# A change to a kernel

A Trainium2 kernel in raw Bass. Each change is traced through the code before it is run; then its result is given, and at the end why.

## The inputs

From the reference program:

~~~python
kernel_name = 'mk_perceiver_d2_seqx_r2_c9a521'
~~~

The reference program's inputs, by name, type and shape:

~~~text
x: float32 [8, 64, 512]
ctx_1024: float32 [8, 512, 512]
mask_BxS2_ik0: int32 [8, 512]
L0_xattn_ln_gamma: float32 [512]
L0_xattn_ln_beta: float32 [512]
L0_xattn_w_q: float32 [512, 1024]
L0_xattn_w_kv: float32 [512, 2048]
L0_xattn_w_out: float32 [1024, 512]
L0_xattn_b_out: float32 [512]
L0_xattn_gate: float32 [1]
L0_attn_Wq: float32 [512, 512]
L0_attn_Wk: float32 [512, 512]
L0_attn_Wv: float32 [512, 512]
L0_attn_Wo: float32 [512, 512]
L0_attn_W_gamma: float32 [16]
L0_attn_b_gamma: float32 [16]
L0_attn_W_lambda: float32 [16]
L0_attn_b_lambda: float32 [16]
L0_ffn_positions: int32 [512]
L0_ffn_theta: float32 [32]
L0_ffn_gamma1: float32 [512]
L0_ffn_gamma2: float32 [512]
L0_ffn_q_w: float32 [512, 1024]
L0_ffn_q_b: float32 [1024]
L0_ffn_k_w: float32 [512, 1024]
L0_ffn_k_b: float32 [1024]
L0_ffn_v_w: float32 [512, 1024]
L0_ffn_v_b: float32 [1024]
L0_ffn_o_w: float32 [1024, 512]
L0_ffn_o_b: float32 [512]
L0_ffn_router_w: float32 [512, 31]
L0_ffn_router_b: float32 [31]
L0_ffn_sh_w1: float32 [512, 512]
L0_ffn_sh_b1: float32 [512]
L0_ffn_sh_w2: float32 [512, 512]
L0_ffn_sh_b2: float32 [512]
L0_ffn_re_w1: float32 [31, 512, 512]
L0_ffn_re_b1: float32 [31, 512]
L0_ffn_re_w2: float32 [31, 512, 512]
L0_ffn_re_b2: float32 [31, 512]
L1_xattn_Wq: float32 [512, 512]
L1_xattn_bq: float32 [512]
L1_xattn_Wk: float32 [512, 512]
L1_xattn_bk: float32 [512]
L1_xattn_Wv: float32 [512, 512]
L1_xattn_bv: float32 [512]
L1_xattn_Wo: float32 [512, 512]
L1_xattn_bo: float32 [512]
L1_attn_Wq: float32 [512, 512]
L1_attn_Wk: float32 [512, 512]
L1_attn_Wv: float32 [512, 512]
L1_attn_Wo: float32 [512, 512]
L1_attn_Wig: float32 [512, 4]
L1_attn_big: float32 [4]
L1_attn_Wfg: float32 [512, 4]
L1_attn_bfg: float32 [4]
L1_attn_norm_w: float32 [4, 128]
L1_attn_Wdown: float32 [512, 512]
L1_ffn_gate_w: float32 [512, 16]
L1_ffn_gate_b: float32 [16]
L1_ffn_w1: float32 [16, 512, 704]
L1_ffn_b1: float32 [16, 704]
L1_ffn_w3: float32 [16, 512, 704]
L1_ffn_b3: float32 [16, 704]
L1_ffn_w2: float32 [16, 704, 512]
L1_ffn_b2: float32 [16, 512]
L1_ffn_sw1: float32 [512, 1408]
L1_ffn_sb1: float32 [1408]
L1_ffn_sw3: float32 [512, 1408]
L1_ffn_sb3: float32 [1408]
L1_ffn_sw2: float32 [1408, 512]
L1_ffn_sb2: float32 [512]
~~~

## The kernel

This version passes the check below. Parts that the changes do not touch are left out, as marked.

~~~python
from contextlib import ExitStack
import concourse.bass as bass
from concourse import mybir
import numpy as np
P = 128
F32 = mybir.dt.float32
F32R = mybir.dt.float32r
I32 = mybir.dt.int32
U32 = mybir.dt.uint32
ALU = mybir.AluOpType
ACT = mybir.ActivationFunctionType
AX_X = mybir.AxisListType.X
NSEQ, SEQ, DIM, CTX = 8, 64, 512, 512
TOK = NSEQ * SEQ
NT = TOK // P
KT = DIM // P
# ... lines 17 to 29 left out
NW = 8
# ... lines 31 to 48 left out
        self.sem, self.n = sem, 0
    def up(self, by=1):
        self.n += by
        return by
class Shared:
    def __init__(self, sem, total, base=0):
        self.sem, self.total, self.base = sem, total, base
    def at(self, n):
        return self.base + n
    def then(self, total):
        return Shared(self.sem, total, self.base + self.total)
def build_program(nc, A, out_dram):
# ... lines 61 to 63 left out
    def sem(name):
        return ctx.enter_context(nc.semaphore(name))
    x = sbuf("x_tok", [P, NT, DIM])
    xn = sbuf("xn_tok", [P, NT, DIM])
# ... lines 68 to 83 left out
    ARENA = 23424
    EXPERTS_END = ARENA - 4 * DIM - 3 * KT * CTX
    arena = sbuf("arena", [P, ARENA])
    banks = [ctx.enter_context(nc.psum_tensor(f"bank{i}", [P, 512], F32)) for i in range(8)]
# ... lines 88 to 102 left out
    def row(name, j=0, n=None):
        a, w = ROWS[name]
        return rows[:, a + j:a + j + (w if n is None else n)]
# ... lines 106 to 109 left out
    def blocks(ap, n):
        return ap.rearrange("p (a b) -> p a b", a=n)
# ... lines 112 to 128 left out
    vec, sca, gps = Tally(sem("vector_own")), Tally(sem("scalar_own")), Tally(sem("gpsimd_own"))
# ... lines 130 to 161 left out
    weights, _filled = {}, [0] * NW
    for _use, _slot, _name, _chunk in LOADS:
        _filled[_slot] += 16
        weights[_use] = Weight(_slot, _name, _chunk, _filled[_slot])
    def load_weight(sp, use):
        w = weights[use]
        sp.dma_start(wslot[w.slot], w.source).then_inc(w.landed, 16)
# ... lines 169 to 172 left out
    def project_tokens(pe, out, lhs, w, j0, n, k0=0, start=True, stop=True):
        for k in range(KT):
            s = pe.matmul(out, lhs(k0 + k), w[:, k, j0:j0 + n], start=(start and k == 0), stop=(stop and k == KT - 1))
        return s
# ... lines 177 to 210 left out
    root_asked, root_done = sem("root_asked"), sem("root_done")
    asked_v, taken_a = Tally(root_asked), Tally(root_asked)
    def root_scalar(act, ap):
        taken_a.up()
        act.wait_ge(root_asked, taken_a.n)
        act.activation(ap, ap, ACT.Sqrt).then_inc(root_done, 1)
    def stat(slot, i):
        return norm_small[:, slot, i, :]
    def layer_statistics(dve, src, slot, i):
        st = stat(slot, i)
        dve.bn_stats(st[:, 0:6], src[:, i, :]).then_inc(vec.sem, vec.up())
        dve.wait_ge(vec.sem, vec.n)
        dve.bn_aggr(st[:, 6:8], st[:, 0:6]).then_inc(vec.sem, vec.up())
        dve.wait_ge(vec.sem, vec.n)
        dve.tensor_scalar(st[:, 8:9], st[:, 7:8], EPS_LN, None, ALU.add).then_inc(root_asked, asked_v.up())
        return asked_v.n
    def layer_scale(dve, src, dst, slot, i, root):
        st = stat(slot, i)
        dve.wait_ge(root_done, root)
        dve.reciprocal(st[:, 8:9], st[:, 8:9]).then_inc(vec.sem, vec.up())
        dve.wait_ge(vec.sem, vec.n)
        return dve.tensor_scalar(dst[:, i, :], src[:, i, :], st[:, 6:7], st[:, 8:9], ALU.subtract, ALU.mult)
    def layer_norm_vector(dve, src, dst, slot, i):
# ... lines 234 to 251 stand in the diff
    out_turned, xnT_a = sem("out_turned"), sem("xnT_a")
    TURN, TURN_IN1 = (1, 2, 3, 5, 6), 4
    def turn_tile(pe, src, i):
# ... lines 255 to 275 stand in the diff
    def output_vector(dve, use, finish, normalise):
        for i in range(NT):
            output_tile_vector(dve, use, i, banks[i % 3], finish, normalise)
    def output_tile_vector(dve, use, i, bank, finish, normalise):
        dve.wait_ge(out_mm, NT * use + i + 1)
        finish(i, bank).then_inc(out_read, 1)
        dve.wait_ge(out_read, NT * use + i + 1)
        normalise(i).then_inc(out_normed, 1)
    def output_scalar(act, use, roots):
        for i in range(NT + 1):
            if i < NT:
                roots(i)
            if i:
                turned_scalar(act, TURN[use], i - 1)
    def turned_scalar(act, turn, i):
        act.wait_ge(out_turned, NT * (turn - 1) + i + 1)
        act.copy(xnT[:, :, i * P:(i + 1) * P], blocks(banks[4 + i][:, :], KT)).then_inc(xnT_a, 1)
    def wait_xnT(e, turn, i=NT - 1):
        e.wait_ge(xnT_a, NT * (turn - 1) + i + 1)
    def finish_plain(dve):
        return lambda i, bank: dve.tensor_tensor(x[:, i, :], bank[:, :], x[:, i, :], ALU.add)
    ctx_in = sem("ctx_in")
    class CrossAttention:
        def __init__(self, layer, head_dim, scale, masked, with_bias, ctx_base, before=None):
# ... lines 300 to 305 left out
            L = Layout(SPLIT_ARENA)
# ... lines 307 to 309 left out
            if layer == 1:
                assert L.at <= EXPERTS_END
                L = Layout(EXPERTS_END)
            self.ctxT = L(KT, CTX)
            self.kT, self.v = [L(KT, CTX), kT1], [L(CTX // P, DIM), v1]
            self.prob = [L(CTX) for _ in range(2)] if masked else [xn[:, i, :] for i in range(2)]
            self.keep = [L(CTX) for _ in range(2)] if masked else []
            self.probT = [blocks(xn[:, i, :], CTX // P) for i in range(2, 4)]
# ... lines 318 to 333 left out
            self.place = {p: i for i, p in enumerate(self.through)}
# ... lines 335 to 353 left out
            def shared(name, total):
                return before.shared[name].then(total) if before else Shared(sem("cross_" + name), total)
# ... lines 356 to 371 left out
        def wait_split_source(self, e, s):
# ... lines 373 to 376 left out
            else:
                w = weights[f"x{self.layer}_{s[1]}{s[2] if self.parts > 1 else ''}"]
                e.wait_ge(w.landed, w.value)
# ... lines 380 to 388 left out
        def split_scalar(self, act, s):
            high, _, src = self.split_tensors(s)
            self.wait_split_source(act, s)
            act.copy(high, src).then_inc(self.high.sem, 1)
        def split_vector(self, dve, s):
            high, low, src = self.split_tensors(s)
            dve.wait_ge(self.high.sem, self.high.at(self.split_no[s]))
            dve.tensor_tensor(low, src, high, ALU.subtract).then_inc(self.low.sem, 1)
# ... lines 397 to 421 left out
        def kv_out(self, e, c, g, bank):
            e.wait_ge(self.kv_mm.sem, self.kv_mm.at(2 * KT * c + g + 1))
            if g < KT:
                if c >= 2:
                    e.wait_ge(self.scored.sem, self.scored.at((c - 1) * self.quads))
# ... lines 427 to 430 left out
        def kv_scalar(self, act, c, g, bank=None):
# ... lines 432 to 434 left out
            dst = self.kv_out(act, c, g, bank)
            if g < KT and self.with_bias:
                act.wait_ge(cols_in, 16)
                act.activation(dst, bank[:, :], ACT.Identity, bias=col("bk", g)).then_inc(self.kv_a.sem, 1)
            else:
                act.copy(dst, bank[:, :]).then_inc(self.kv_a.sem, 1)
        def kv_vector(self, dve, c, g):
            if self.evac[c, g][0] != "v":
                return
            dst = self.kv_out(dve, c, g, self.kv_bank(c, g))
            dve.tensor_copy(dst, self.kv_bank(c, g)[:, :]).then_inc(self.kv_v.sem, 1)
        def queries_tensor(self, pe, tiles):
            for m in tiles:
                bank = self.bank_free(pe, self.place["q", m])
                w = weights[f"x{self.layer}_q{m // KT if self.parts > 1 else ''}"]
                pe.wait_ge(w.landed, w.value)
                project_into(pe, bank[:, :], w.view, (m % KT) * P, P, lambda k: xnT[:, k, :]).then_inc(self.q_mm.sem, 1)
# ... lines 452 to 459 left out
        def blocks_gpsimd(self, pool):
# ... lines 461 to 463 left out
            for n, (c, u) in enumerate(self.units):
                pool.wait_ge(self.q_a.sem, self.q_a.at(u + 1))
                if n >= 2:
                    pool.wait_ge(self.scored.sem, self.scored.at(n - 1))
# ... lines 468 to 474 left out
        def scores_tensor(self, pe, n):
# ... lines 476 to 481 left out
            half = P // 2
# ... lines 483 to 497 left out
            last.then_inc(self.scored.sem, 1)
        def softmax_vector(self, dve, n):
            c, u = self.units[n]
            dve.wait_ge(self.scored.sem, self.scored.at(n + 1))
            for s in range(2):
                k = 2 * n + s
                bank, st, pr = banks[3 + s], self.stat[:, k % 4, :], self.prob[s]
                if self.masked:
                    dve.wait_ge(self.mask_made, c + 1)
                    if n >= 1:
                        dve.wait_ge(self.turned.sem, self.turned.at(k - 1))
                    dve.tensor_tensor_reduce(out=pr, in0=bank[:, :], in1=self.keep[c % 2], scale=1.0, scalar=-3.0e38,
                                             op0=ALU.add, op1=ALU.max, accum_out=st[:, 0:1]).then_inc(vec.sem, vec.up())
                else:
                    dve.reduce_max(st[:, 0:1], bank[:, :], AX_X).then_inc(vec.sem, vec.up())
                dve.wait_ge(vec.sem, vec.n)
                dve.tensor_scalar(st[:, 1:2], st[:, 0:1], -self.scale, None, ALU.mult).then_inc(self.topped.sem, 1)
            for s in range(2):
                k = 2 * n + s
                st, pr = self.stat[:, k % 4, :], self.prob[s]
                dve.wait_ge(self.exped.sem, self.exped.at(k + 1))
                dve.reciprocal(st[:, 3:4], st[:, 2:3]).then_inc(vec.sem, vec.up())
                dve.wait_ge(vec.sem, vec.n)
                dve.tensor_scalar(pr, pr, st[:, 3:4], None, ALU.mult).then_inc(self.normed.sem, 1)
        def softmax_scalar(self, act, n):
            for s in range(2):
                k = 2 * n + s
                st, pr = self.stat[:, k % 4, :], self.prob[s]
                source = pr if self.masked else banks[3 + s][:, :]
                act.wait_ge(self.topped.sem, self.topped.at(k + 1))
                if n >= 1:
                    act.wait_ge(self.turned.sem, self.turned.at(k - 1))
                act.activation(pr, source, ACT.Exp, bias=st[:, 1:2], scale=self.scale,
                               accum_out=st[:, 2:3]).then_inc(self.exped.sem, 1)
        def turn_tensor(self, pe, n):
            for s in range(2):
# ... lines 534 to 539 left out
                last.then_inc(self.turned.sem, 1)
        def turn_scalar(self, act, n):
            for s in range(2):
                act.wait_ge(self.turned.sem, self.turned.at(2 * n + s + 1))
                if n >= 1:
                    act.wait_ge(self.valued.sem, self.valued.at(n))
                act.copy(self.probT[s], blocks(banks[5 + s][:, :], CTX // P)).then_inc(self.probT_a.sem, 1)
# ... lines 547 to 646 left out
    x0.stat = small_layout()(4, 8)
    x1.stat = small_layout()(4, 8)
# ... lines 649 to 671 left out
    def cross0_scalar(act):
# ... lines 673 to 685 left out
        act.activation(tanh_gate, row("gate"), ACT.Tanh).then_inc(gate_a, 1)
        output_scalar(act, 0, lambda i: layer_norm_scalar(act, 0, i))
    def cross0_vector(dve):
        for s in x0.split_order[0:3 * KT]:
            x0.split_vector(dve, s)
        roots = []
        for i in range(NT):
            dve.wait_ge(x_in[i], 16)
            roots.append(layer_statistics(dve, x, 0, i))
        for i in range(NT):
            layer_scale(dve, x, xn, 0, i, roots[i]).then_inc(vec.sem, vec.up())
        dve.wait_ge(vec.sem, vec.n)
        roots = [layer_statistics(dve, xn, 1, i) for i in range(NT)]
        for i in range(NT):
            layer_scale(dve, xn, xn, 1, i, roots[i]).then_inc(first_normed, 1)
# ... lines 701 to 708 left out
        def finish_gated(i, bank):
            dve.wait_ge(rows_in, 16)
            dve.tensor_tensor(xn[:, i, :], bank[:, :], row("b_out"), ALU.add).then_inc(vec.sem, vec.up())
            dve.wait_ge(vec.sem, vec.n)
            dve.wait_ge(gate_a, 1)
            return dve.scalar_tensor_tensor(out=x[:, i, :], in0=xn[:, i, :], scalar=tanh_gate, in1=x[:, i, :],
                                            op0=ALU.mult, op1=ALU.add)
        output_vector(dve, 0, finish_gated, lambda i: layer_norm_vector(dve, x, xn, 0, i))
    def cross0_tensor(pe):
# ... lines 718 to 720 left out
        for i in range(NT):
            pe.wait_ge(first_normed, i + 1)
            for k in range(KT):
                s = pe.transpose(banks[4 + k][:, i * P:(i + 1) * P], xn[:, i, k * P:(k + 1) * P], ident[:, :])
# ... lines 725 to 728 left out
        pe.wait_ge(x0.out_v.sem, x0.out_v.at(len(x0.units)))
        output_tensor(pe, 0, x0.qT, ["x0_o0", "x0_o1"], xn)
    LIN_UNITS = [(i, j) for i in range(NT) for j in range(4)]
# ... lines 732 to 738 stand in the diff
    L = Layout()
    lin_qT, lin_vT, k_tok, yT = L(KT, TOK), L(KT, TOK), L(NT, DIM), L(KT, TOK)
    ksq = L(NT, DIM)
    decay = [L(KT, P) for _ in range(4)]
    L(3 * SEQ)
    decay += [L(KT, P) for _ in range(4)]
# ... lines 745 to 755 left out
    def linear_tensor(pe):
        w = weights["lin_k"]
        pe.wait_ge(w.landed, w.value)
        for i in range(NT):
            if i == NT - 1:
                turn_last(pe, 0, xn)
            wait_xnT(pe, TURN[0], i)
            project_tokens(pe, banks[LIN_K[i]][:, :], lambda k, i=i: xnT[:, k, i * P:(i + 1) * P], w.view, 0,
                           DIM).then_inc(lin_mm.sem, 1)
        for g, name in ((1, "lin_q"), (2, "lin_v")):
            w = weights[name]
            pe.wait_ge(w.landed, w.value)
            for m in range(KT):
                if g == 2:
                    pe.wait_ge(lin_v.sem, lin_v.at(NT))
                project_into(pe, banks[(4 * g + m) % 8][:, :], w.view, m * P, P, lambda k: xnT[:, k, :]).then_inc(lin_mm.sem, 1)
        pe.wait_ge(lin_a.sem, lin_a.at(1))
# ... lines 773 to 783 stand in the diff
            s.then_inc(lin_scored.sem, 1)
        def outcome(i):
            pe.wait_ge(lin_decayed.sem, lin_decayed.at(4 * i + 4))
            if i == 0:
                pe.wait_ge(lin_pool.sem, lin_pool.at(2))
            if i >= 2:
                pe.wait_ge(lin_out, i - 1)
            for hm in range(KT):
                for j in range(4):
                    r, h = 32 * j, 4 * hm + j
                    s = pe.matmul(banks[6 + i % 2][r:r + 32, hm * P:(hm + 1) * P], k_tok[:, i, 32 * h:32 * h + 32],
                                  decay[(4 * i + j) % 8][:, hm, :], start=True, stop=True)
            s.then_inc(lin_valued.sem, 1)
        for t in range(LN):
            i, j = LIN_UNITS[t]
# ... lines 799 to 801 left out
            if t >= 2:
                pe.wait_ge(lin_logged, t - 1)
            for hm in range(KT):
                c = i * HEADS + 4 * hm + j
# ... lines 806 to 818 stand in the diff
            dve.tensor_copy(k_tok[:, i, :], banks[LIN_K[i]][:, :]).then_inc(lin_v.sem, 1)
        dve.wait_ge(lin_pool.sem, lin_pool.at(1))
        dve.tensor_reduce(lg["n2"], by_head(ksq), AX_X, ALU.add).then_inc(gate_v.sem, 1)
# ... lines 822 to 831 left out
        s3 = blocks(lg["sum"], NT)
        for z, w, b in (("zg", "W_gamma", "b_gamma"), ("zl", "W_lambda", "b_lambda")):
            d3 = blocks(lg[z], NT)
            dve.tensor_tensor(d3, s3, over_middle(row(w), NT), ALU.mult).then_inc(vec.sem, vec.up())
            dve.wait_ge(vec.sem, vec.n)
            dve.scalar_tensor_tensor(out=d3, in0=d3, scalar=1.0 / 32, in1=over_middle(row(b), NT), op0=ALU.mult,
# ... lines 838 to 847 left out
        dve.tensor_scalar(lg["one_rho"], lg["one_rho"], -1.0, 1.0, ALU.mult, ALU.add).then_inc(lin_v.sem, 1)
        dve.wait_ge(lin_cum, 1)
        dve.tensor_copy(lg["minus_L"], banks[4][:, 0:G]).then_inc(vec.sem, vec.up())
# ... lines 851 to 863 stand in the diff
                if t >= 8:
# ... lines 865 to 875 stand in the diff
        for m in range(KT):
            act.wait_ge(lin_mm.sem, lin_mm.at(NT + m + 1))
            act.copy(lin_qT[:, m, :], banks[4 + m][:, :]).then_inc(lin_a.sem, 1)
# ... lines 879 to 886 left out
        def outcome(i):
            act.wait_ge(lin_valued.sem, lin_valued.at(i + 1))
            act.copy(yT[:, :, i * P:(i + 1) * P], blocks(banks[6 + i % 2][:, :], KT)).then_inc(lin_out, 1)
# ... lines 890 to 896 stand in the diff
            layer_norm_scalar(act, 0, i)
            rms_norm_scalar(act, i)
        output_scalar(act, 1, roots)
    def linear_gpsimd(pool):
# ... lines 901 to 905 left out
        for t in range(LN):
            i, j = LIN_UNITS[t]
            if t >= 4:
                pool.wait_ge(lin_logged, t - 3)
            pool.tensor_tensor(less[t % 4], over_middle(mask_ji[:, :], KT), over_last(blocks(lg["minus_L"], NT)[:, i, j::4], P),
# ... lines 911 to 913 left out
    self_scored, self_topped, self_exped = lin_scored.then(NT), Shared(sem("topped"), LN), lin_exped.then(LN)
    self_masked, self_inverse, self_normed = Shared(sem("masked"), LN), Shared(sem("inverse"), LN), sem("self_normed")
    self_turned, self_prob = Shared(sem("turned"), LN), Shared(sem("prob"), LN)
    self_valued, self_out = lin_valued.then(LN // 2), Shared(sem("out"), LN // 2)
    L = Layout()
# ... lines 919 to 924 stand in the diff
    pos, turns = L(SEQ), L(SEQ)
    self_oT = L(8, TOK)
    S = small_layout()
# ... lines 928 to 934 stand in the diff
        for n, waits in (("q1", (x0.low.sem, x0.low.at(x0.weight_split("k", 1)))), ("q2", (x0.low.sem, x0.low.at(x0.weight_split("v", 1)))),
                         ("k1", (out_mm, NT)), ("k2", (out_mm, NT)),
                         ("v0", (lin_mm.sem, lin_mm.at(NT))), ("v1", (lin_mm.sem, lin_mm.at(NT + KT))), ("o0", (lin_mm.sem, lin_mm.at(NT + 2 * KT))),
# ... lines 938 to 944 stand in the diff
            i, half = divmod(g, 2)
            w = weights[f"self_v{half}"]
            pe.wait_ge(w.landed, w.value)
            if g == 2:
                pe.wait_ge(self_a.sem, self_a.at(2 + 8 + ROPE_BANK.index(VALUE_BANK[g]) + 1))
            elif g > 2:
                pe.wait_ge(self_a.sem, self_a.at(4 * KT + g))
            project_tokens(pe, banks[VALUE_BANK[g]][:, :], lambda k, i=i: xnT[:, k, i * P:(i + 1) * P], w.view, 0,
                           DIM).then_inc(self_mm.sem, 1)
        wait_xnT(pe, TURN[1], 0)
        for g in VALUES_FIRST:
            values(g)
        turn_last(pe, 1, xn)
        wait_xnT(pe, TURN[1])
        n = 0
        for wa, wb in (("self_q1", "self_q2"), ("self_k1", "self_k2")):
            for m in range(KT):
                for name in (wa, wb):
                    w = weights[name]
                    pe.wait_ge(w.landed, w.value)
                    if n >= 6:
                        pe.wait_ge(self_a.sem, self_a.at(n - 5))
                    project_into(pe, banks[ROPE_BANK[n % 8]][:, :], w.view, m * P, P,
                                 lambda k: xnT[:, k, :]).then_inc(self_mm.sem, 1)
                    n += 1
        for g in VALUES_THEN:
            values(g)
        def scores(i):
            if i == 0:
                pe.wait_ge(rope_v, 8 * 2)
            else:
                pe.wait_ge(self_masked.sem, self_masked.at(4 * i))
            for hm in range(KT):
                for half, (qq, kk) in enumerate(((q1, k1), (q2, k2))):
                    for j in range(4):
                        r = 32 * j
                        s = pe.matmul(banks[j][:, hm * P:(hm + 1) * P], qq[r:r + 32, hm, i * P:(i + 1) * P],
                                      kk[r:r + 32, hm, i * P:(i + 1) * P], start=(half == 0), stop=(half == 1))
            s.then_inc(self_scored.sem, 1)
# ... lines 984 to 990 left out
        def outcome(pair):
            i = pair // 2
            if pair % 2 == 0:
                pe.wait_ge(self_a.sem, self_a.at(4 * KT + 2 * (i + 1)))
            if pair >= 1:
                pe.wait_ge(self_out.sem, self_out.at(pair))
            pe.wait_ge(self_prob.sem, self_prob.at(2 * pair + 2))
            for hm in range(KT):
                for half in range(2):
                    h, m = 4 * hm + 2 * (pair % 2) + half, 2 * pair + half
# ... lines 1001 to 1006 stand in the diff
            if t in VALUES_AT:
                values(VALUES_AT[t])
            if 2 <= t < LN + 2:
# ... lines 1010 to 1017 stand in the diff
        C1 = float(np.float32(6.28125))
        C2 = float(np.frombuffer((np.frombuffer(np.float32(2 * np.pi - C1).tobytes(), np.uint32)
                                  & np.uint32(0xFFFFF000)).tobytes(), np.float32)[0])
# ... lines 1021 to 1026 left out
        for dst, shift in ((sin, 0.0), (cos, PI / 2)):
# ... lines 1028 to 1033 left out
            src = ang
            for c in (C1, C2, C3):
                dve.wait_ge(vec.sem, vec.n)
                dve.scalar_tensor_tensor(out=dst, in0=turns, scalar=-c, in1=src, op0=ALU.mult,
                                         op1=ALU.add).then_inc(vec.sem, vec.up())
                src = dst
            dve.wait_ge(vec.sem, vec.n)
            if shift:
                dve.tensor_scalar(dst, dst, shift, None, ALU.add).then_inc(vec.sem, vec.up())
                dve.wait_ge(vec.sem, vec.n)
            dve.tensor_scalar(dst, dst, PI, -PI, ALU.min, ALU.max).then_inc(rope_angle, 1)
        ta = rope_tmp[0]
        for n in range(2 * KT):
            m, (o1, o2) = n % KT, ((q1, q2), (k1, k2))[n // KT]
            dve.wait_ge(self_a.sem, self_a.at(2 + 2 * n + 2))
            dve.wait_ge(rope_sin, 2)
            dve.tensor_tensor(by_seq(o1[:, m, :]), by_seq(ta), rope_cos, ALU.mult)
            dve.tensor_tensor(by_seq(o2[:, m, :]), by_seq(ta), rope_sn, ALU.mult).then_inc(vec.sem, vec.up())
            dve.wait_ge(vec.sem, vec.n)
            dve.wait_ge(rope_p.sem, rope_p.at(2 * n + 1))
# ... lines 1054 to 1060 stand in the diff
                if t >= 4:
                    dve.wait_ge(self_turned.sem, self_turned.at(t - 3))
                dve.tensor_tensor(pr, blocks(banks[t % 4][:, :], KT), over_middle(mask_ij[:, :], KT),
                                  ALU.add).then_inc(self_masked.sem, 1)
                dve.wait_ge(self_masked.sem, self_masked.at(t + 1))
                dve.tensor_reduce(self_mx[:, u, :], pr, AX_X, ALU.max).then_inc(vec.sem, vec.up())
                dve.wait_ge(vec.sem, vec.n)
                dve.tensor_scalar(self_mx[:, u, :], self_mx[:, u, :], -SELF_SCALE, None, ALU.mult).then_inc(self_topped.sem, 1)
            if 1 <= t <= LN:
# ... lines 1070 to 1087 stand in the diff
            act.activation(ap, ap, ACT.Sin).then_inc(rope_sin, 1)
        def values(g):
            i, half = divmod(g, 2)
            act.wait_ge(self_mm.sem, self_mm.at(g + 1 if g < 2 else 4 * KT + g + 1))
            act.copy(v_tok[:, i, half * DIM:(half + 1) * DIM], banks[VALUE_BANK[g]][:, :]).then_inc(self_a.sem, 1)
        for g in VALUES_FIRST:
            values(g)
        ta, tb = rope_tmp[0:2]
        for n in range(2 * KT):
# ... lines 1097 to 1100 left out
            act.wait_ge(cols_in, 16)
            act.activation(ta, banks[ROPE_BANK[(2 * n) % 8]][:, :], ACT.Identity, bias=col(ba, m)).then_inc(self_a.sem, 1)
            act.wait_ge(self_mm.sem, self_mm.at(2 + 2 * n + 2))
# ... lines 1104 to 1110 stand in the diff
                for hm in range(KT):
                    s = act.activation(pr[:, hm, :], pr[:, hm, :], ACT.Exp, bias=self_mx[:, u, hm:hm + 1],
                                       scale=SELF_SCALE, accum_out=self_sm[:, u, hm:hm + 1])
# ... lines 1114 to 1126 stand in the diff
        for n in range(2 * KT):
            pool.wait_ge(self_a.sem, self_a.at(2 + 2 * n + 2))
            pool.wait_ge(rope_sin, 2)
# ... lines 1130 to 1133 left out
        for m in range(LN):
# ... lines 1135 to 1138 left out
    moe_sems = {n: sem("moe_" + n) for n in (
        "routed", "shifted", "exped", "gates", "ranked", "slots", "counted", "over", "turned", "gatesT", "bias_mm",
# ... lines 1141 to 1145 left out
    class Experts:
        def __init__(self, layer, n, chosen, hidden_tiles, last_first, L, S, before=None):
# ... lines 1148 to 1162 left out
            self.gather = [arena[:, ARENA - (i + 1) * DIM:ARENA - i * DIM] for i in range(4)]
            self.totals = {"routed": 1, "shifted": 1, "exped": 1, "gates": 1, "ranked": 1, "slots": 2, "counted": 1,
                           "over": 1, "turned": 1, "gatesT": 1, "bias_mm": NT, "bias_v": NT,
# ... lines 1166 to 1170 left out
            self.s = {k: Shared(moe_sems[k], self.totals[k], base[k]) for k in self.totals}
# ... lines 1172 to 1184 left out
        def route_tile(self, pe, i, name, bank):
            w, n = weights[name], self.n
            pe.wait_ge(w.landed, w.value)
            return project_tokens(pe, bank[:, i * n:(i + 1) * n], lambda k: xnT[:, k, i * P:(i + 1) * P], w.view, 0, n)
# ... lines 1189 to 1227 left out
        def place_tensor(self, pe, rank_bank, count_bank, turn_bank):
# ... lines 1229 to 1241 left out
            s.then_inc(self.raised("turned"), 1)
# ... lines 1243 to 1274 left out
        def place_scalar(self, act, turn_bank):
            self.wait(act, "turned", 1)
# ... lines 1277 to 1338 left out
        def rows_vector(self, dve, ex):
# ... lines 1340 to 1342 left out
            dve.tensor_copy(self.tokT[ex % 2], blocks(banks[ex % 2][:, :], KT)).then_inc(self.raised("tok_v"), 1)
        def down_tensor(self, pe, ex, w2):
            if ex >= 2:
                self.wait(pe, "out_a", ex - 1)
            pe.wait_ge(w2.landed, w2.value)
# ... lines 1348 to 1368 left out
        def combine_gpsimd(self, pool):
            self.wait(pool, "slots", 2)
            self.wait_stored(pool)
            for j in range(NT * self.chosen):
                i, k = divmod(j, self.chosen)
                buf, landed, _ = self.back_buffer(j)
# ... lines 1375 to 1378 left out
                pool.indirect_dma_start(
                    out=buf, out_offset=None, in_=expert_out[self.layer],
                    in_offset=bass.IndirectOffsetOnAxis(ap=self.first_at[:, i, k:k + 1], axis=0)).then_inc(landed, 16)
        def combine_vector(self, dve, i):
            for k in range(self.chosen):
                j = i * self.chosen + k
                buf, landed, value = self.back_buffer(j)
                dve.wait_ge(landed, value)
# ... lines 1387 to 1489 left out
        def rest_vector(self, dve, activate=None):
            r = self.r
            self.rest_begin(dve)
            for ex in range(self.n):
                for c in range(3):
# ... lines 1495 to 1497 left out
                    dve.tensor_copy(self.tokT_long[:, :, c * P:(c + 1) * P],
                                    blocks(banks[0][:, :], KT)).then_inc(r["v"], 1)
# ... lines 1500 to 1535 left out
    sh_mm, sh_a = Shared(sem("sh_mm"), KT + NT), Shared(sem("sh_a"), KT)
    sh_v, sh_pool = Shared(sem("sh_v"), NT), Shared(sem("sh_pool"), NT)
    x1_normed = sem("in1_normed")
    L = Layout()
# ... lines 1540 to 1549 left out
    def plain_tensor(pe, g):
        m, bank = g % KT, banks[g % KT]
        if g < KT:
            project_into(pe, bank[:, :], weights["x1_k"].view, m * P, P, lambda k: x1.ctxT[:, k, :]).then_inc(x1.kv_mm.sem, 1)
# ... lines 1554 to 1556 left out
    def experts0_sync(sp):
        for name, waits in (("sh_w1", (self_mm.sem, self_mm.at(17))), ("sh_w2", (self_mm.sem, self_mm.at(18))), ("router", (self_mm.sem, self_mm.at(23))),
                            ("e0_w1", (self_mm.sem, self_mm.at(24))), ("e0_w2", (out_mm, 3 * NT)), ("x1_k", (self_mm.sem, self_mm.at(9))),
# ... lines 1560 to 1562 left out
        sp.wait_ge(out_mm, 3 * NT)
        x1.load_context(sp, 0)
        sp.wait_ge(out_normed, 3 * NT)
        sp.dma_start(token_rows.rearrange("(i p) d -> p i d", p=P), an[:, :, :]).then_inc(moe0.raised("rows_out"), 16)
        sp.dma_start(moe0.b2[0:E0, :], A["L0_ffn_re_b2"]).then_inc(b2_in, 16)
        moe0.list_sync(sp)
        def load_rest(e, ex, landed):
            for j in (1, 2):
                e.dma_start(wslot[j - 1], A[f"L0_ffn_re_w{j}"][ex]).then_inc(landed, 16)
        def rest(e):
            moe0.rest_sync(e, load_rest)
            e.wait_ge(moe0.r["mm"], moe0.down_mm(E0 - 1, 2))
            for name in ("x1_k", "x1_v"):
                e.dma_start(wslot[weights[name].slot], weights[name].source).then_inc(moe0.r["w_in"], 16)
        for ex in range(1, E0):
# ... lines 1578 to 1581 left out
            if ex == 1:
                sp.wait_ge(out_mm, 3 * NT)
# ... lines 1584 to 1597 left out
    def experts0_tensor(pe):
        w1 = weights["sh_w1"]
        def half_tile(m, half):
            pe.wait_ge(w1.landed, w1.value)
            c = half * TOK // 2
            return project_into(pe, banks[m][:, c:c + TOK // 2], w1.view, m * P, P, lambda k: xnT[:, k, c:c + TOK // 2])
        for i in range(NT - 1):
            wait_xnT(pe, TURN[2], i)
# ... lines 1606 to 1609 left out
        wait_xnT(pe, TURN[2])
# ... lines 1611 to 1613 left out
        for m in SH_ORDER[2:]:
            project_into(pe, banks[m][:, :], w1.view, m * P, P, lambda k: xnT[:, k, :]).then_inc(sh_mm.sem, 1)
        pe.wait_ge(weights["x1_k"].landed, weights["x1_k"].value)
# ... lines 1617 to 1622 left out
        pe.wait_ge(w.landed, w.value)
# ... lines 1624 to 1630 left out
        pe.wait_ge(weights["x1_v"].landed, weights["x1_v"].value)
# ... lines 1632 to 1639 left out
        for ex in range(E0):
            w1 = weights[f"e{ex}_w1"]
            pe.wait_ge(w1.landed, w1.value)
# ... lines 1643 to 1659 left out
    def experts0_vector(dve):
# ... lines 1661 to 1684 left out
        for i in range(NT):
            moe0.combine_vector(dve, i)
            layer_norm_vector(dve, x, xn, 0, i).then_inc(x1_normed, 1)
    def gelu0(act, ex, m, h, bank):
        return act.activation(h, bank, ACT.Gelu, bias=col("re_b1", HT0 * ex + m))
# ... lines 1690 to 1731 left out
    def experts0_gpsimd(pool):
        for i in range(NT):
            pool.wait_ge(out_normed, 2 * NT + i + 1)
            pool.tensor_tensor(xn[:, i, :], xn[:, i, :], an[:, i, :], ALU.add).then_inc(gps.sem, gps.up())
            pool.wait_ge(gps.sem, gps.n)
            pool.tensor_tensor(x[:, i, :], xn[:, i, :], x[:, i, :], ALU.add).then_inc(gps.sem, gps.up())
            pool.wait_ge(gps.sem, gps.n)
            pool.tensor_tensor(x[:, i, :], x[:, i, :], row("sh_b2"), ALU.add).then_inc(sh_pool.sem, 1)
# ... lines 1740 to 1757 left out
    def cross1_vector(dve):
        x1.attend_vector(dve)
        def finish_bias(i, bank):
            dve.tensor_tensor(xn[:, i, :], bank[:, :], row("bo"), ALU.add).then_inc(vec.sem, vec.up())
# ... lines 1762 to 1775 left out
    ls_exped, ls_floor, ls_weighted, ls_inverse = self_exped.then(NT), sem("ls_floor"), lin_decayed.then(NT), self_inverse.then(NT)
# ... lines 1777 to 1779 left out
    NH, SOFT_CAP = 4, 15.0
    L = Layout()
# ... lines 1782 to 1796 left out
    def lstm_tensor(pe):
        def gates(i):
            w = weights["lstm_ifg"]
            pe.wait_ge(w.landed, w.value)
            wait_xnT(pe, TURN[3], i)
# ... lines 1802 to 1805 left out
        pe.wait_ge(w.landed, w.value)
        project_tokens(pe, banks[1][:, :], lambda k: xnT[:, k, 0:P], w.view, 0, DIM).then_inc(ls_mm.sem, 1)
# ... lines 1808 to 1810 left out
        pe.wait_ge(w.landed, w.value)
        for m in range(KT):
            project_into(pe, banks[LS_Q[m]][:, :], w.view, m * P, P, lambda k: xnT[:, k, :]).then_inc(ls_mm.sem, 1)
# ... lines 1814 to 1817 left out
        pe.wait_ge(w.landed, w.value)
        for m in range(KT):
            if m >= 2:
                pe.wait_ge(ls_a.sem, ls_a.at(m - 1))
            project_into(pe, banks[LS_K[m]][:, :], w.view, m * P, P, lambda k: xnT[:, k, :]).then_inc(ls_mm.sem, 1)
        def project_tile(name, i, at):
            w = weights[name]
            pe.wait_ge(w.landed, w.value)
# ... lines 1826 to 1884 left out
    def lstm_vector(dve):
        dve.wait_ge(ls_mm.sem, ls_mm.at(2))
        dve.wait_ge(rows_in, 16)
        dve.tensor_tensor(ifg, blocks(banks[3][:, 0:8 * NT], NT), over_middle(row("b_ifg"), NT), ALU.add).then_inc(ls_gate_v.sem, 1)
# ... lines 1889 to 1897 left out
        roots = {}
        def centre(i):
            st = head_rstd[:, i * NH:(i + 1) * NH]
            dve.wait_ge(root_done, roots[i])
            dve.reciprocal(st, st).then_inc(vec.sem, vec.up())
# ... lines 1903 to 1907 left out
        for t in range(NT + 2):
# ... lines 1909 to 1928 left out
            if t < NT:
                i = t
                dve.wait_ge(ls_spread.sem, ls_spread.at(i + 1))
                dve.tensor_tensor(ls_D[i % 2], blocks(banks[i % 2][:, :], NH), mask_h, ALU.add).then_inc(ls_masked.sem, 1)
# ... lines 1933 to 1940 left out
            if 2 <= t:
# ... lines 1942 to 1956 left out
                dve.tensor_scalar(head_rstd[:, i * NH:(i + 1) * NH], head_mv[:, i * NH:(i + 1) * NH, 1], 1e-6, None,
                                  ALU.add).then_inc(root_asked, asked_v.up())
# ... lines 1959 to 1963 left out
    def lstm_scalar(act):
# ... lines 1965 to 1985 left out
        for t in range(NT + 2):
# ... lines 1987 to 1998 left out
            if 1 <= t <= NT:
# ... lines 2000 to 2005 left out
                act.copy(ls_CTb[n % 2], blocks(banks[2][:, :], NH)).then_inc(ls_CT.sem, 1)
# ... lines 2007 to 2009 left out
        for i in range(NT + 1):
            if i < NT:
                act.wait_ge(ls_hT_mm, i + 1)
                act.copy(ls_hT[:, :, i * P:(i + 1) * P], blocks(banks[2 + i % 2][:, :], KT)).then_inc(ls_hT_a, 1)
# ... lines 2014 to 2018 left out
    def lstm_gpsimd(pool):
        pool.wait_ge(rows_in, 16)
        def scale(i):
            pool.wait_ge(ls_a.sem, ls_a.at(1 + 2 * KT + OUTPUT_AT[i] + 1))
            pool.tensor_tensor(ls_o[:, i, :], ls_o[:, i, :], row("norm_w"), ALU.mult).then_inc(ls_scaled, 1)
# ... lines 2024 to 2031 left out
    L = Layout()
# ... lines 2033 to 2058 left out
    def dma_expert(sp, slot, kind, ex, landed):
        buf = slots1[slot]
        if kind == 2:
            full = (HT1 - 1) * DIM
            sp.dma_start(buf[:, 0:full], A["L1_w2_full"][ex]).then_inc(landed, 16)
            sp.dma_start(buf[:, full:full + DIM], A["L1_w2_last"][ex]).then_inc(landed, 16)
        else:
            sp.dma_start(buf[:, 0:KT * INTER1], A["L1_w1" if kind == 0 else "L1_w3"][ex]).then_inc(landed, 16)
    def load_expert(sp, n):
        dma_expert(sp, n % 8, n % 3, n // 3, expert_in[n % 8])
    def experts1_sync(sp):
        sp.wait_ge(x1.q_mm.sem, x1.q_mm.at(x1.tiles))
        load_weight(sp, "gate")
        for name, waits in (("s0_w1", (out_mm, 4 * NT)), ("s0_w3", (ls_mm.sem, ls_mm.at(6))), ("s0_w2", (ls_mm.sem, ls_mm.at(11))),
# ... lines 2073 to 2078 left out
        sp.wait_ge(out_normed, 5 * NT)
        sp.dma_start(token_rows.rearrange("(i p) d -> p i d", p=P), xn[:, :, :]).then_inc(moe1.raised("rows_out"), 16)
        for name, waits in (("s2_w1", (out_mm, 5 * NT)), ("s2_w3", (moe1.raised("routed"), moe1.s["routed"].at(1))),
# ... lines 2082 to 2098 left out
    def shared_down_tensor(pe, g):
        w2 = weights[f"s{g}_w2"]
        pe.wait_ge(w2.landed, w2.value)
# ... lines 2102 to 2116 left out
    def experts1_tensor(pe):
        first = (weights["s0_w1"], weights["s0_w3"])
        def half_tile(j, half):
            w, c = first[j], half * TOK // 2
            pe.wait_ge(w.landed, w.value)
            return project_into(pe, banks[sh1_bank(0) + j][:, c:c + TOK // 2], w.view, 0, P, lambda k: xnT[:, k, c:c + TOK // 2])
        for i in range(NT - 1):
            wait_xnT(pe, TURN[4], i)
# ... lines 2125 to 2128 left out
        wait_xnT(pe, TURN[4])
# ... lines 2130 to 2132 left out
        for g, tiles in enumerate(GROUPS):
            w1, w3 = weights[f"s{g}_w1"], weights[f"s{g}_w3"]
            pe.wait_ge(w1.landed, w1.value)
            pe.wait_ge(w3.landed, w3.value)
            for t in tiles:
# ... lines 2138 to 2141 left out
                project_into(pe, banks[sh1_bank(t)][:, :], w1.view, (t % 4) * P, P, lambda k: xnT[:, k, :]).then_inc(sh1_mm.sem, 1)
                if t >= 2:
                    pe.wait_ge(sh1_v.sem, sh1_v.at(t - 1))
                project_into(pe, banks[sh1_bank(t) + 1][:, :], w3.view, (t % 4) * P, P, lambda k: xnT[:, k, :]).then_inc(sh1_mm.sem, 1)
# ... lines 2146 to 2415 left out
~~~

## The check

Each version is built for the chip and then run in the instruction-level simulator with its race detector on. The run must end, and the outputs must be finite and agree with the reference within bounds. A version can fail by a data race, a semaphore race, a deadlock, NaN or inf, wrong values, a read of memory that it has not written, or a refusal by the build. The simulator fills memory that was never written with NaN and refuses most reads of bytes that still belong to an earlier tile. The race detector takes semaphore waits and drains, with what follows from them, as order. Queue order serves between TensorE's matmuls and transposes, except in the row-tile case below; on another engine it does not order a compute instruction's write after an earlier compute instruction's read, whatever the distance. It also counts as data races, when nothing orders them, two engines on one PSUM bank and 32-partition quadrant, reads included; two matmuls from different row tiles of one tiling mode into one bank and quadrant; and two Pool instructions in which different Q7 cores both read or both write the same 16 partitions, the cores being counted from each operand's start partition. A wait on an engine's compute instruction covers its earlier compute instructions. Most reads of SBUF or PSUM bytes last written under another tensor's name are refused, padding included.

## Change 1, to the kernel above

~~~diff
--- before.py
+++ after.py
@@ -234,18 +234,23 @@
         return layer_scale(dve, src, dst, slot, i, layer_statistics(dve, src, slot, i))
     def layer_norm_scalar(act, slot, i):
         root_scalar(act, stat(slot, i)[:, 8:9])
-    def rms_norm_vector(dve, src, dst, gamma, i):
+    def rms_statistics(dve, src, i):
         st = stat(1, i)
         dve.tensor_tensor_reduce(out=square[:, :], in0=src[:, i, :], in1=src[:, i, :], scale=1.0 / DIM, scalar=0.0,
                                  op0=ALU.mult, op1=ALU.add, accum_out=st[:, 0:1]).then_inc(vec.sem, vec.up())
         dve.wait_ge(vec.sem, vec.n)
         dve.tensor_scalar(st[:, 1:2], st[:, 0:1], EPS_LN, None, ALU.add).then_inc(root_asked, asked_v.up())
-        dve.wait_ge(root_done, asked_v.n)
+        return asked_v.n
+    def rms_scale(dve, src, dst, gamma, i, root):
+        st = stat(1, i)
+        dve.wait_ge(root_done, root)
         dve.reciprocal(st[:, 1:2], st[:, 1:2]).then_inc(vec.sem, vec.up())
         dve.wait_ge(vec.sem, vec.n)
         dve.wait_ge(rows_in, 16)
         return dve.scalar_tensor_tensor(out=dst[:, i, :], in0=src[:, i, :], scalar=st[:, 1:2], in1=gamma,
                                         op0=ALU.mult, op1=ALU.mult)
+    def rms_norm_vector(dve, src, dst, gamma, i):
+        return rms_scale(dve, src, dst, gamma, i, rms_statistics(dve, src, i))
     def rms_norm_scalar(act, i):
         root_scalar(act, stat(1, i)[:, 1:2])
     out_mm, out_read, out_normed = sem("out_mm"), sem("out_read"), sem("out_normed")
@@ -255,21 +260,27 @@
         for k in range(KT):
             s = pe.transpose(banks[4 + i][:, k * P:(k + 1) * P], src[:, i, k * P:(k + 1) * P], ident[:, :])
         s.then_inc(out_turned, 1)
+    def output_tile(pe, srcT, names, i, bank):
+        for n, name in enumerate(names):
+            w = weights[name]
+            pe.wait_ge(w.landed, w.value)
+            s = project_tokens(pe, bank[:, :], lambda k: srcT[:, k, i * P:(i + 1) * P], w.view, 0, DIM, k0=n * KT,
+                               start=(n == 0), stop=(n == len(names) - 1))
+        s.then_inc(out_mm, 1)
+    def output_order(pe, use, project, src):
+        for i in range(NT):
+            project(i)
+            if i > 0:
+                pe.wait_ge(out_normed, NT * use + i)
+                turn_tile(pe, src, i - 1)
     def output_tensor(pe, use, srcT, names, src, make=None, n_banks=3):
-        for name in names:
-            pe.wait_ge(weights[name].landed, weights[name].value)
-        for i in range(NT):
+        def project(i):
             if make:
                 make(i)
             if i >= n_banks:
                 pe.wait_ge(out_read, NT * use + i - n_banks + 1)
-            for n, name in enumerate(names):
-                s = project_tokens(pe, banks[i % n_banks][:, :], lambda k, i=i: srcT[:, k, i * P:(i + 1) * P],
-                                   weights[name].view, 0, DIM, k0=n * KT, start=(n == 0), stop=(n == len(names) - 1))
-            s.then_inc(out_mm, 1)
-            if i > 0:
-                pe.wait_ge(out_normed, NT * use + i)
-                turn_tile(pe, src, i - 1)
+            output_tile(pe, srcT, names, i, banks[i % n_banks])
+        output_order(pe, use, project, src)
     def turn_last(pe, use, src):
         pe.wait_ge(out_normed, NT * use + NT)
         turn_tile(pe, src, NT - 1)
@@ -732,7 +743,7 @@
     LN = len(LIN_UNITS)
     lin_mm, lin_a, lin_v = Shared(sem("mm"), NT + 2 * KT), Shared(sem("a"), 2 * KT), Shared(sem("v"), NT + 1)
     lin_pool, lin_cum = Shared(sem("pool"), 2 + LN), sem("lin_cum")
-    lin_spread, lin_scored = Shared(sem("spread"), LN), Shared(sem("scored"), NT)
+    lin_spread, lin_scored = Shared(sem("spread"), LN), Shared(sem("scored"), 2 * NT)
     lin_logged, lin_exped, lin_decayed = sem("lin_logged"), Shared(sem("exped"), LN), Shared(sem("weighted"), LN)
     lin_valued, lin_out = Shared(sem("valued"), NT), sem("lin_out")
     gate_v, gate_s = Shared(sem("gate_v"), 5), Shared(sem("gate_s"), 4)
@@ -773,11 +784,11 @@
         pe.wait_ge(gate_s.sem, gate_s.at(4))
         pe.wait_ge(tables, UPTO)
         pe.matmul(banks[4][:, 0:G], upto[:, :], lg["log"][:, :], start=True, stop=True).then_inc(lin_cum, 1)
-        def scores(i):
+        def scores(i, part):
             if i:
-                pe.wait_ge(lin_decayed.sem, lin_decayed.at(4 * i))
+                pe.wait_ge(lin_decayed.sem, lin_decayed.at(4 * i - 2 + 2 * part))
             for hm in range(KT):
-                for j in range(4):
+                for j in (2 * part, 2 * part + 1):
                     r = 32 * j
                     s = pe.matmul(banks[j][:, hm * P:(hm + 1) * P], lin_vT[r:r + 32, hm, i * P:(i + 1) * P],
                                   lin_qT[r:r + 32, hm, i * P:(i + 1) * P], start=True, stop=True)
@@ -806,13 +817,22 @@
                 s = pe.matmul(banks[4 + t % 2][:, hm * P:(hm + 1) * P], lg["L"][:, c:c + 1].to_broadcast([P, P]),
                               ident[:, :], start=True, stop=True)
             s.then_inc(lin_spread.sem, 1)
-            if j == 0:
-                scores(i)
-                if i:
-                    outcome(i - 1)
-        outcome(NT - 1)
-        pe.wait_ge(lin_out, NT)
-        output_tensor(pe, 1, yT, ["lin_o"], xn)
+            if t == 0:
+                scores(0, 0)
+                scores(0, 1)
+            elif j == 3 and i + 1 < NT:
+                scores(i + 1, 0)
+            elif j == 1 and i:
+                scores(i, 1)
+                outcome(i - 1)
+        def projected(i):
+            if i < 2:
+                pe.wait_ge(lin_logged, LN - 1 + i)
+            if i == 1:
+                outcome(NT - 1)
+            pe.wait_ge(lin_out, i + 1)
+            output_tile(pe, yT, ["lin_o"], i, banks[4 + i])
+        output_order(pe, 1, projected, xn)
     def linear_vector(dve):
         for i in range(NT):
             dve.wait_ge(lin_mm.sem, lin_mm.at(i + 1))
@@ -851,13 +871,6 @@
         dve.wait_ge(vec.sem, vec.n)
         dve.tensor_scalar(lg["L"], lg["minus_L"], -1.0, None, ALU.mult).then_inc(gate_v.sem, 1)
         for t in range(LN + 1):
-            if t >= 1:
-                n = t - 1
-                dve.wait_ge(lin_exped.sem, lin_exped.at(n + 1))
-                i, j = LIN_UNITS[n]
-                dve.wait_ge(lin_scored.sem, lin_scored.at(i + 1))
-                dve.tensor_tensor(decay[n % 8], blocks(banks[j][:, :], KT), decay[n % 8],
-                                  ALU.mult).then_inc(lin_decayed.sem, 1)
             if t < LN:
                 dve.wait_ge(lin_spread.sem, lin_spread.at(t + 1))
                 dve.wait_ge(lin_pool.sem, lin_pool.at(2 + t + 1))
@@ -865,11 +878,19 @@
                     dve.wait_ge(lin_valued.sem, lin_valued.at((t - 8) // 4 + 1))
                 dve.tensor_tensor(decay[t % 8], blocks(banks[4 + t % 2][:, :], KT), less[t % 4],
                                   ALU.add).then_inc(lin_logged, 1)
+            if t >= 1:
+                n = t - 1
+                i, j = LIN_UNITS[n]
+                dve.wait_ge(lin_exped.sem, lin_exped.at(n + 1))
+                dve.wait_ge(lin_scored.sem, lin_scored.at(2 * i + j // 2 + 1))
+                dve.tensor_tensor(decay[n % 8], blocks(banks[j][:, :], KT), decay[n % 8],
+                                  ALU.mult).then_inc(lin_decayed.sem, 1)
         def normalise(i):
             layer_norm_vector(dve, x, xn, 0, i).then_inc(vec.sem, vec.up())
             dve.wait_ge(vec.sem, vec.n)
             return rms_norm_vector(dve, xn, xn, row("gamma1"), i)
-        output_vector(dve, 1, finish_plain(dve), normalise)
+        for i in range(NT):
+            output_tile_vector(dve, 1, i, banks[4 + i], finish_plain(dve), normalise)
     def linear_scalar(act):
         act.wait_ge(gate_v.sem, gate_v.at(1))
         act.activation(lg["rn"], lg["n2"], ACT.Sqrt).then_inc(gate_s.sem, 1)
@@ -890,7 +911,7 @@
         for t in range(LN):
             act.wait_ge(lin_logged, t + 1)
             act.activation(decay[t % 8], decay[t % 8], ACT.Exp).then_inc(lin_exped.sem, 1)
-            if t % 4 == 1 and t > 4:
+            if t % 4 == 2 and t > 4:
                 outcome(t // 4 - 1)
         outcome(NT - 1)
         def roots(i):
@@ -919,6 +940,7 @@
     q1, q2, k1, k2 = (L(KT, TOK) for _ in range(4))
     v_tok = L(NT, 2 * DIM)
     cos, sin, ang = L(SEQ), L(SEQ), L(SEQ)
+    ROPE_AT = L.at
     rope_tmp = [L(DIM) for _ in range(4)]
     soft = [L(KT, P) for _ in range(4)]
     self_probT = [L(KT, P) for _ in range(4)]
@@ -928,7 +950,7 @@
     self_mx, self_sm = S(4, 4), S(4, 4)
     SELF_SCALE = 64 ** -0.5
     rope_cos, rope_sn = over_middle(cos, NSEQ), over_middle(sin, NSEQ)
-    an = q1
+    an = arena[:, ROPE_AT:ROPE_AT + NT * DIM].rearrange("p (i d) -> p i d", i=NT)
     def by_seq(ap):
         return ap.rearrange("p (b s) -> p b s", b=NSEQ)
     def selfattn_sync(sp):
@@ -938,7 +960,8 @@
                          ("o1", (out_mm, 2 * NT))):
             sp.wait_ge(*waits)
             load_weight(sp, f"self_{n}")
-    VALUES_FIRST, VALUES_THEN, VALUES_AT = (0, 1), (2,), {1: 3, 3: 4, 5: 5, 7: 6, 9: 7}
+    VALUES_FIRST, VALUES_THEN, VALUES_AT = (0, 1), (2,), {0: 3, 1: 4, 3: 5, 5: 6, 7: 7}
+    PROJECT_AT = 8
     VALUE_BANK, ROPE_BANK = (3, 1, 7, 7, 7, 7, 7, 7), (0, 2, 4, 5, 6, 7, 3, 1)
     def selfattn_tensor(pe):
         def values(g):
@@ -1001,6 +1024,22 @@
                     s = pe.matmul(banks[6][64 * half:64 * half + 64, hm * P:(hm + 1) * P], v_tok[:, i, 64 * h:64 * h + 64],
                                   self_probT[m % 4][:, hm, :], start=True, stop=True)
             s.then_inc(self_valued.sem, 1)
+        def project(i, half):
+            if half == 0:
+                pe.wait_ge(self_out.sem, self_out.at(2 * i + 2))
+                if i == 0:
+                    pe.wait_ge(self_a.sem, self_a.at(4 * KT + 8))
+                else:
+                    pe.wait_ge(out_read, NT * 2 + i)
+            w = weights[f"self_o{half}"]
+            pe.wait_ge(w.landed, w.value)
+            s = project_tokens(pe, banks[7][:, :], lambda k: self_oT[:, k, i * P:(i + 1) * P], w.view, 0, DIM, k0=half * KT,
+                               start=(half == 0), stop=(half == 1))
+            if half:
+                s.then_inc(out_mm, 1)
+        def turned(i):
+            pe.wait_ge(out_normed, NT * 2 + i + 1)
+            turn_tile(pe, an, i)
         for t in range(LN + 3):
             if t < LN and t % 4 == 0:
                 scores(t // 4)
@@ -1010,8 +1049,14 @@
                 turn(t - 2)
             if t >= 4 and t % 2 == 0:
                 outcome(t // 2 - 2)
-        pe.wait_ge(self_out.sem, self_out.at(LN // 2))
-        output_tensor(pe, 2, self_oT, ["self_o0", "self_o1"], an)
+            if t >= PROJECT_AT and t % 4 < 2:
+                project(t // 4 - 2, t % 4)
+        pe.wait_ge(self_prob.sem, self_prob.at(LN))
+        for i in range(2):
+            turned(i)
+        for half in range(2):
+            project(NT - 1, half)
+        turned(2)
     def selfattn_vector(dve):
         PI = float(np.pi)
         ROUND = 1.5 * 2.0 ** 23
@@ -1054,7 +1099,19 @@
             dve.tensor_tensor(o1[:, m, :], o1[:, m, :], rope_tmp[2], ALU.subtract).then_inc(rope_v, 1)
             dve.wait_ge(rope_p.sem, rope_p.at(2 * n + 2))
             dve.tensor_tensor(o2[:, m, :], o2[:, m, :], rope_tmp[3], ALU.add).then_inc(rope_v, 1)
-        for t in range(LN + 3):
+        def finish_attention(i, bank):
+            dve.tensor_tensor(xn[:, i, :], bank[:, :], xn[:, i, :], ALU.add).then_inc(vec.sem, vec.up())
+            dve.wait_ge(vec.sem, vec.n)
+            return dve.tensor_tensor(xn[:, i, :], xn[:, i, :], row("o_b"), ALU.add)
+        def finish(i):
+            dve.wait_ge(out_mm, NT * 2 + i + 1)
+            finish_attention(i, banks[7]).then_inc(out_read, 1)
+            dve.wait_ge(out_read, NT * 2 + i + 1)
+            roots[i] = rms_statistics(dve, xn, i)
+        def normalise(i):
+            rms_scale(dve, xn, an, row("gamma2"), i, roots[i]).then_inc(out_normed, 1)
+        roots = {}
+        for t in range(LN + 4):
             if t < LN:
                 u, pr = t % 4, soft[t % 4]
                 dve.wait_ge(self_scored.sem, self_scored.at(t // 4 + 1))
@@ -1070,18 +1127,19 @@
                 m = (t - 1) % 4
                 dve.wait_ge(self_exped.sem, self_exped.at(t))
                 dve.reciprocal(self_sm[:, m, :], self_sm[:, m, :]).then_inc(self_inverse.sem, 1)
-            if t >= 4 and t % 2 == 0:
+            if 4 <= t < LN + 3 and t % 2 == 0:
                 pair = t // 2 - 2
                 i, f = pair // 2, pair % 2
                 vb = cols[:, COLS["v_b"][0] + f:COLS["v_b"][0] + 8:2]
                 dve.wait_ge(self_valued.sem, self_valued.at(pair + 1))
                 dve.tensor_tensor(self_oT[:, f::2, i * P:(i + 1) * P], blocks(banks[6][:, :], KT), over_last(vb, P),
                                   ALU.add).then_inc(self_out.sem, 1)
-        def finish_attention(i, bank):
-            dve.tensor_tensor(xn[:, i, :], bank[:, :], xn[:, i, :], ALU.add).then_inc(vec.sem, vec.up())
-            dve.wait_ge(vec.sem, vec.n)
-            return dve.tensor_tensor(xn[:, i, :], xn[:, i, :], row("o_b"), ALU.add)
-        output_vector(dve, 2, finish_attention, lambda i: rms_norm_vector(dve, xn, an, row("gamma2"), i))
+            if t >= PROJECT_AT + 2 and t % 4 == 2:
+                finish(t // 4 - 2)
+            if t >= PROJECT_AT + 2 and t % 4 == 3:
+                normalise(t // 4 - 2)
+        finish(NT - 1)
+        normalise(NT - 1)
     def selfattn_scalar(act):
         for n, ap in enumerate((sin, cos)):
             act.wait_ge(rope_angle, 2 + n)
@@ -1104,7 +1162,7 @@
             act.activation(tb, banks[ROPE_BANK[(2 * n + 1) % 8]][:, :], ACT.Identity, bias=col(bb, m)).then_inc(self_a.sem, 1)
         for g in VALUES_THEN:
             values(g)
-        for t in range(LN + 2):
+        for t in range(LN + 4):
             if t < LN:
                 u, pr = t % 4, soft[t % 4]
                 act.wait_ge(self_topped.sem, self_topped.at(t + 1))
@@ -1114,13 +1172,17 @@
                 s.then_inc(self_exped.sem, 1)
             if t in VALUES_AT:
                 values(VALUES_AT[t])
-            if 2 <= t:
+            if 2 <= t < LN + 2:
                 m = t - 2
                 act.wait_ge(self_turned.sem, self_turned.at(m + 1))
                 if m >= 4:
                     act.wait_ge(self_valued.sem, self_valued.at(m // 2 - 1))
                 act.copy(self_probT[m % 4], blocks(banks[4 + m % 2][:, :], KT)).then_inc(self_prob.sem, 1)
-        output_scalar(act, 2, lambda i: rms_norm_scalar(act, i))
+            if t >= PROJECT_AT + 2 and t % 4 == 2:
+                rms_norm_scalar(act, t // 4 - 2)
+        rms_norm_scalar(act, NT - 1)
+        for i in range(NT):
+            turned_scalar(act, TURN[2], i)
     def selfattn_gpsimd(pool):
         pool.iota(ang.bitcast(I32), pattern=[[1, SEQ]], base=0, channel_multiplier=0).then_inc(rope_angle, 1)
         tb, tc, td = rope_tmp[1:4]
~~~

### Trace

1. Hunks in order:
   - The RMS norm splits into `rms_statistics` and `rms_scale` (`square`, `stat(1, i)`, `root_asked`, `root_done`).
   - `output_tensor` splits into `output_tile` and `output_order`; the weight wait moves next to its matmuls.
   - `lin_scored` total goes from 4 to 8.
   - Linear `scores(i, part)` handles two banks at a time.
   - The linear tail uses `projected` with banks 4 to 7.
   - The linear DVE loop logs t before it decays t-1, and its output reads `banks[4 + i]`.
   - ACT `outcome` moves from t%4==1 to t%4==2.
   - `an` moves from `q1` to `ROPE_AT`; `VALUES_AT` shifts earlier.
   - Self-attention PE, DVE and ACT loops interleave projection in bank 7, normalising and turning.

2. RMS split. Does the root count still match? `rms_statistics` returns `asked_v.n`, and `rms_scale` waits `root_done` for that value. ACT adds one per request, in order. The statistics write `st[:, 1:2]`, and ACT and DVE touch it after that. The composed `rms_norm_vector` issues the old sequence exactly.

3. `output_tile` waits each weight before its matmuls: `pe.wait_ge(w.landed, w.value)`. For two names, k0 is 0 then 4, start on the first and stop on the second. The one out_mm increment is on the last matmul. The cross users keep the `out_read` wait.

4. Scored counts. PE at t=0 gives 1 and 2; t=3 runs scores(1,0), giving 3; t=5 runs scores(1,1), giving 4; t=15 has i+1=4 and does nothing. DVE waits `2 * i + j // 2 + 1`: unit 0 needs 1, unit 3 needs 2, unit 4 needs 3, unit 15 needs 8. All match. `self_scored = lin_scored.then(NT)` starts 8 up, following the new total.

5. Are score banks free? scores(1,0) waits decayed 2, units 0 and 1, the readers of banks 0 and 1. scores(1,1) waits 4, covering banks 2 and 3. For i=3 the numbers are 10 and 12. Each bank j receives row tile 32j only, so two row tiles do not meet in one bank.

6. Can this loop stall? At PE t=3 decayed 2 needs DVE iteration 2, which first logs t=2; that spread is issued. At PE t=5 decayed 4 needs logging of unit 4, also issued. The spread at t waits `lin_logged` t-1, freeing its alternating bank. DVE t=8 waits valued 1, issued at PE t=5; t=12 waits valued 2, issued at PE t=9. ACT t=6 waits valued 1, t=10 valued 2, t=14 valued 3 from PE t=13. outcome(2) needs lin_out 1, given at ACT t=6. There is no cycle.

7. Linear tail banks. projected(0) uses bank 4, last spread at t=14: it waits lin_logged 15, which covers unit 14. projected(1) uses bank 5 and waits 16. Outcome(3) then writes bank 7 after lin_out 2, when ACT has read outcome(1). projected(2) uses bank 6 after lin_out 3; projected(3) uses bank 7 after lin_out 4. `turn_tile(0)` overwrites bank 4 only after out_normed 5, behind DVE's bank read; tiles 1 and 2 follow likewise. `turn_last` takes bank 7 after out_normed 8. yT tile i is behind lin_out i+1.

8. Self-attention values. g=3 at t=0 waits self_a 19: 2 first values + 16 rope copies + g=2. ACT executes g=2 before its loop. g=4 waits 20, supplied at ACT t=0 after an exp whose scores PE already issued. g=5 waits 21 at t=3, g=7 waits 23 at t=7. Outcomes need 18, 20, 22, 24 at t=4, 8, 12, 16; g=7 is complete from ACT t=7. Self_mm numbers keep their order, so the printed weight reload thresholds still name the same matmuls.

9. Bank 7 projection. At t=8 project(0,0) waits self_out 2 (DVE t=6) and self_a 24 (ACT t=7). ACT t=7 needs topped 8, hence scored 2 from PE t=4 and turned 4 from PE t=5. project(0,1) at t=9 raises out_mm to 9. project(1,0) at t=12 waits out_read 9, raised by DVE finish(0) at t=10. The accumulation stays open over two trips, but nothing else targets bank 7 meanwhile: turns use 4 and 5, outcomes 6, scores 0 to 3.

10. Is there a three-engine cycle at t=10? DVE first masks unit 10 and sets topped 11, needs exped 10, then waits valued 4 (PE t=10), then out_mm 9. PE outcome(3) waits self_prob 8, from ACT t=9. ACT at t=10 executes exp(10) and the copy for m=8, then waits the root request from finish(0). DVE t=11 needs exped 11, issued before the ACT root, and normalise(0) follows. The ACT m=8 copy needs turn(8) at PE t=10, one of whose hidden waits concerns softmax normalisation; the printed inverse 9 comes at DVE t=9.

11. Last trips. PE t=16 and 17 project tile 2 after out_read 10 (DVE t=14). DVE t=18 handles pair 7, then finish(2); t=19 normalises tile 2. The guard `t < LN + 3` permits t=18. ACT t=18 gives root(2). PE then waits self_prob 16 (ACT t=17), which frees banks 4 and 5 for turned(0) and turned(1), behind out_normed 9 and 10. project(3,0) waits self_out 8 and out_read 11. turned(2) uses bank 6, whose last DVE read is covered by self_out 8. DVE finish(3) waits out_mm 12, ACT root(3) follows, then the ACT copies. Tile 3 still goes through a later `turn_last` into bank 7, after normed 12.

12. The new `an` is 4*512=2048 elements from `ROPE_AT`, exactly `rope_tmp[0..3]`. First write is normalise(0) at DVE t=11. Could an old DVE or Pool rope read be open? Scores wait `rope_v` 16, and DVE waits self_scored; DVE also waited rope_p after the Pool products. Those waits close the hazard. The move also avoids the q1 tiles that later scores still read. The rearranged view has the same `[P, NT, DIM]` shape and tensor name `arena`.

13. Do later buffers overlap the new `an`, at elements 12480 to 14528, while Pool and the `token_rows` DMA read it? The experts' layout at lines 1540 to 1549 is left out, as is the placement of `square`, now used during softmax. Nothing printed shows an overlap.

14. Added operands: DVE reads one PSUM input per instruction in `finish_attention`, with xn and rows in SBUF. The Trainium skill's PSUM page allows at most one PSUM tensor input to VectorE, which holds here. PE alone writes banks 4 to 7 for projections.

15. No printed line yields a fault. The riskiest new access is normalise(0) writing `an` over rope scratch, closed by `rope_v` 16 then self_scored; the unseen expert layout is the remaining risk. A pass is forecast.

Verdict before the run: it passes the check (chance of passing: 75 in 100).

### Result

The version passed the check. It also gave the right result on a Trainium2 chip.

## Why change 1 passed

A near version deadlocked:

~~~text
DeadlockException: Deadlock detected!
simulate(): machine quiescent with 31 timeline(s) still parked — deadlock:
  core 0 I-126: parked on SemWait { wait: SyncWait { sync_type: semaphore, id: 120, ant_name: Some("out_mm"), wait_mode: sem_ge_imm, wait_value: Some(8), wait_reg: None }, receive_overhead_ns: 0 }
  core 0 I-13851: parked on SemWait { wait: SyncWait { sync_type: semaphore, id: 119, ant_name: Some("root_done"), wait_mode: sem_ge_imm, wait_value: Some(13), wait_reg: None }, receive_overhead_ns: 7 }
[cut]
~~~

From that version to this one:

~~~diff
--- before.py
+++ after.py
@@ -829,5 +829,5 @@
             if i < 2:
                 pe.wait_ge(lin_logged, LN - 1 + i)
-            elif i == 2:
+            if i == 1:
                 outcome(NT - 1)
             pe.wait_ge(lin_out, i + 1)
~~~

The linear tail could most easily have locked up. In `linear_scalar`, ACT runs its last `outcome(NT - 1)`, which waits `lin_valued.at(4)`, before it serves any `roots(i)`. In `output_order`, PE runs `project(1)`, then waits `out_normed` 5 before it turns tile 0.

DVE raises that 5 only after `normalise(0)`, which needs the roots. `cross0_vector` asks for 4 + 4 + 4 = 12, so the 13th is tile 0's first root in the linear stage. PE's `outcome(NT - 1)` must therefore be issued before the `out_normed` 5 wait. `if i == 1: outcome(NT - 1)` does that.

The near version placed it at `elif i == 2`, in `project(2)`, behind that wait. PE waited for DVE, DVE for ACT's root, and ACT for PE's fourth outcome. The message prints the wait on `root_done` 13, and one on `out_mm` 8, which the cycle keeps from being reached. The PE and ACT waits are in the cut part, so those two links come from the code.

The rule is the code's: each engine issues its own stream in order, so a producer placed behind a wait that depends on its own result is never issued.

The trace in hindsight. The forecast was right. Step 7 comes nearest: it places outcome(3) in `projected(1)`, after `lin_out` 2 and ahead of the `out_normed` 5 turn. It tests this for bank reuse only. Step 6 closes the waits inside the unit loop but does not follow ACT's `outcome(NT - 1)`, which stands before `roots(i)`. The cycle that the near version shows was therefore never tested, and step 15 names the `an` move as the riskiest access instead.



Step 13 left the experts' layout and the placement of `square` open, and step 10 left part of the turn waits open. The pass and the correct chip result show no failure there.

To carry over. When a last producer step is moved into an interleaved projection loop, list what the consuming engine does after its wait for that step, and check that no earlier wait in the producer's stream needs that later work.
